# Layer-start rescheduling of the GNN pre-LN kernel: LN2 transposed residuals moved from GpSimd to VectorE, with value-weight preparation, query copies and attention-unit steps reordered

A Trainium2 kernel in raw Bass, reviewed for correctness before it was run.

## The reference

~~~python
import numpy as np
import jax
import jax.numpy as jnp
def _softmax(x, axis=-1):
    return jax.nn.softmax(x, axis=axis)
def _gelu(x):
    return jax.nn.gelu(x, approximate=True)
def _silu(x):
    return jax.nn.silu(x)
def _sigmoid(x):
    return jax.nn.sigmoid(x)
def _layernorm(x, axis=-1, eps=1e-05):
    m = jnp.mean(x, axis=axis, keepdims=True)
    v = jnp.var(x, axis=axis, keepdims=True)
    return (x - m) / jnp.sqrt(v + eps)
def _scatter_add(tgt, idx, src, axis=0):
    return tgt.at[idx].add(src)
def _segment_sum(src, seg, n):
    return jax.ops.segment_sum(src, seg, n)
kernel_name = 'mk_gnn_preln_d1_gnn_r16_673c24'
def setup_inputs(seed: int=0):
    np.random.seed(seed)
    _w = jnp.asarray
    def _rec_inputs():
        import jax
        import jax.numpy as jnp
        _gk = jax.random.key(seed)
        x = 7.22e-05 + 1 * jax.random.normal(jax.random.fold_in(_gk, 1), (1024, 512), jnp.float32)
        src = jax.random.randint(jax.random.fold_in(_gk, 2), (16384,), 0, 1024, jnp.int32)
        dst = jax.random.randint(jax.random.fold_in(_gk, 3), (16384,), 0, 1024, jnp.int32)
        _o = jnp.argsort(dst, stable=True)
        src = src[_o]
        dst = dst[_o]
        return (x, src, dst)
    x, src, dst = _rec_inputs()
    def _L0_gnn_setup():
        import jax, jax.numpy as jnp
        import numpy as np
        N, D, BS, M, DC, H, DH, L, E = (1024, 512, 16, 256, 512, 8, 64, 4, 16384)
        EPS = 1e-05
        def _ln(x, w, b):
            mu = jnp.mean(x, -1, keepdims=True)
            var = jnp.var(x, -1, keepdims=True)
            return (x - mu) * jax.lax.rsqrt(var + EPS) * w + b
        def _gcn(x, src, dst, W, b, n):
            deg = jax.ops.segment_sum(jnp.ones_like(src, dtype=x.dtype), dst, num_segments=n)
            dinv = jnp.where(deg > 0, deg ** (-0.5), 0.0)
            norm = dinv[src] * dinv[dst]
            h = x @ W
            out = jax.ops.segment_sum(h[src] * norm[:, None], dst, num_segments=n)
            return out + b
        def _attn(xf, cond, Wq, Wk, Wv, Wo):
            n, d = xf.shape
            xb = xf.reshape(BS, n // BS, d)
            q = (xb @ Wq).reshape(BS, -1, H, DH)
            k = (cond @ Wk).reshape(BS, -1, H, DH)
            v = (cond @ Wv).reshape(BS, -1, H, DH)
            att = jnp.einsum('bnhd,bmhd->bhnm', q, k) * DH ** (-0.5)
            w = jax.nn.softmax(att, axis=-1)
            o = jnp.einsum('bhnm,bmhd->bnhd', w, v).reshape(BS, -1, H * DH)
            return (o @ Wo).reshape(n, d)
        key = jax.random.key(seed)
        ks = jax.random.split(key, 24)
        s = lambda fi, fo: (2.0 / (fi + fo)) ** 0.5
        inp = {'x': jax.random.normal(ks[0], (N, D), jnp.float32), 'edge_index': jax.random.randint(ks[1], (2, E), 0, N, jnp.int64), 'cond': jax.random.normal(ks[2], (BS, M, DC), jnp.float32), 'bn_w': jnp.ones((D,), jnp.float32), 'bn_b': jnp.zeros((D,), jnp.float32), 'gcn_in_w': jax.random.normal(ks[3], (D, D), jnp.float32) * s(D, D), 'gcn_in_b': jnp.zeros((D,), jnp.float32), 'gcn_out_w': jax.random.normal(ks[4], (D, D), jnp.float32) * s(D, D), 'gcn_out_b': jnp.zeros((D,), jnp.float32), 'Wq': jax.random.normal(ks[5], (L, D, H * DH), jnp.float32) * s(D, H * DH), 'Wk': jax.random.normal(ks[6], (L, DC, H * DH), jnp.float32) * s(DC, H * DH), 'Wv': jax.random.normal(ks[7], (L, DC, H * DH), jnp.float32) * s(DC, H * DH), 'Wo': jax.random.normal(ks[8], (L, H * DH, D), jnp.float32) * s(H * DH, D), 'ln2_w': jnp.ones((L, D), jnp.float32), 'ln2_b': jnp.zeros((L, D), jnp.float32), 'ln3_w': jnp.ones((L, D), jnp.float32), 'ln3_b': jnp.zeros((L, D), jnp.float32), 'geglu_w': jax.random.normal(ks[9], (L, D, 8 * D), jnp.float32) * s(D, 8 * D), 'geglu_b': jnp.zeros((L, 8 * D), jnp.float32), 'ffo_w': jax.random.normal(ks[10], (L, 4 * D, D), jnp.float32) * s(4 * D, D), 'ffo_b': jnp.zeros((L, D), jnp.float32)}
        return inp
    _L0_gnn_all = _L0_gnn_setup()
    _L0_gnn_in = {k: v for k, v in _L0_gnn_all.items() if k in ('cond', 'bn_w', 'bn_b', 'gcn_in_w', 'gcn_in_b', 'gcn_out_w', 'gcn_out_b', 'Wq', 'Wk', 'Wv', 'Wo', 'ln2_w', 'ln2_b', 'ln3_w', 'ln3_b', 'geglu_w', 'geglu_b', 'ffo_w', 'ffo_b')}
    del _L0_gnn_all
    return {'x': x, 'src': src, 'dst': dst, 'L0_gnn_cond': _L0_gnn_in['cond'], 'L0_gnn_bn_w': _L0_gnn_in['bn_w'], 'L0_gnn_bn_b': _L0_gnn_in['bn_b'], 'L0_gnn_gcn_in_w': _L0_gnn_in['gcn_in_w'], 'L0_gnn_gcn_in_b': _L0_gnn_in['gcn_in_b'], 'L0_gnn_gcn_out_w': _L0_gnn_in['gcn_out_w'], 'L0_gnn_gcn_out_b': _L0_gnn_in['gcn_out_b'], 'L0_gnn_Wq': _L0_gnn_in['Wq'], 'L0_gnn_Wk': _L0_gnn_in['Wk'], 'L0_gnn_Wv': _L0_gnn_in['Wv'], 'L0_gnn_Wo': _L0_gnn_in['Wo'], 'L0_gnn_ln2_w': _L0_gnn_in['ln2_w'], 'L0_gnn_ln2_b': _L0_gnn_in['ln2_b'], 'L0_gnn_ln3_w': _L0_gnn_in['ln3_w'], 'L0_gnn_ln3_b': _L0_gnn_in['ln3_b'], 'L0_gnn_geglu_w': _L0_gnn_in['geglu_w'], 'L0_gnn_geglu_b': _L0_gnn_in['geglu_b'], 'L0_gnn_ffo_w': _L0_gnn_in['ffo_w'], 'L0_gnn_ffo_b': _L0_gnn_in['ffo_b']}
def reference(x, src, dst, L0_gnn_cond, L0_gnn_bn_w, L0_gnn_bn_b, L0_gnn_gcn_in_w, L0_gnn_gcn_in_b, L0_gnn_gcn_out_w, L0_gnn_gcn_out_b, L0_gnn_Wq, L0_gnn_Wk, L0_gnn_Wv, L0_gnn_Wo, L0_gnn_ln2_w, L0_gnn_ln2_b, L0_gnn_ln3_w, L0_gnn_ln3_b, L0_gnn_geglu_w, L0_gnn_geglu_b, L0_gnn_ffo_w, L0_gnn_ffo_b):
    import jax
    import jax.numpy as jnp
    def _L0_gnn_ref(x, edge_index, cond, bn_w, bn_b, gcn_in_w, gcn_in_b, gcn_out_w, gcn_out_b, Wq, Wk, Wv, Wo, ln2_w, ln2_b, ln3_w, ln3_b, geglu_w, geglu_b, ffo_w, ffo_b):
        import jax, jax.numpy as jnp
        import numpy as np
        N, D, BS, M, DC, H, DH, L, E = (1024, 512, 16, 256, 512, 8, 64, 4, 16384)
        EPS = 1e-05
        def _ln(x, w, b):
            mu = jnp.mean(x, -1, keepdims=True)
            var = jnp.var(x, -1, keepdims=True)
            return (x - mu) * jax.lax.rsqrt(var + EPS) * w + b
        def _gcn(x, src, dst, W, b, n):
            deg = jax.ops.segment_sum(jnp.ones_like(src, dtype=x.dtype), dst, num_segments=n)
            dinv = jnp.where(deg > 0, deg ** (-0.5), 0.0)
            norm = dinv[src] * dinv[dst]
            h = x @ W
            out = jax.ops.segment_sum(h[src] * norm[:, None], dst, num_segments=n)
            return out + b
        def _attn(xf, cond, Wq, Wk, Wv, Wo):
            n, d = xf.shape
            xb = xf.reshape(BS, n // BS, d)
            q = (xb @ Wq).reshape(BS, -1, H, DH)
            k = (cond @ Wk).reshape(BS, -1, H, DH)
            v = (cond @ Wv).reshape(BS, -1, H, DH)
            att = jnp.einsum('bnhd,bmhd->bhnm', q, k) * DH ** (-0.5)
            w = jax.nn.softmax(att, axis=-1)
            o = jnp.einsum('bhnm,bmhd->bnhd', w, v).reshape(BS, -1, H * DH)
            return (o @ Wo).reshape(n, d)
        n = x.shape[0]
        loops = jnp.arange(n)
        src = jnp.concatenate([edge_index[0], loops])
        dst = jnp.concatenate([edge_index[1], loops])
        x_in = x
        mu = jnp.mean(x, 0)
        var = jnp.var(x, 0)
        h = (x - mu) * jax.lax.rsqrt(var + EPS) * bn_w + bn_b
        h = _gcn(h, src, dst, gcn_in_w, gcn_in_b, n)
        for i in range(L):
            a = _attn(_ln(h, ln2_w[i], ln2_b[i]), cond, Wq[i], Wk[i], Wv[i], Wo[i])
            h = h + a
            u = _ln(h, ln3_w[i], ln3_b[i]) @ geglu_w[i] + geglu_b[i]
            val, gate = jnp.split(u, 2, axis=-1)
            f = val * jax.nn.gelu(gate, approximate=False)
            h = h + f @ ffo_w[i] + ffo_b[i]
        h = _gcn(h, src, dst, gcn_out_w, gcn_out_b, n)
        return h + x_in
    edge_index = jnp.stack([src, dst])
    h = jnp.maximum(_layernorm(x, axis=-1), 0.0)
    x = x + _L0_gnn_ref(h, edge_index, L0_gnn_cond, L0_gnn_bn_w, L0_gnn_bn_b, L0_gnn_gcn_in_w, L0_gnn_gcn_in_b, L0_gnn_gcn_out_w, L0_gnn_gcn_out_b, L0_gnn_Wq, L0_gnn_Wk, L0_gnn_Wv, L0_gnn_Wo, L0_gnn_ln2_w, L0_gnn_ln2_b, L0_gnn_ln3_w, L0_gnn_ln3_b, L0_gnn_geglu_w, L0_gnn_geglu_b, L0_gnn_ffo_w, L0_gnn_ffo_b)
    return x
_drawn_inputs = setup_inputs
def setup_inputs(seed=0):
    import zlib
    import numpy as np
    out = dict(_drawn_inputs(seed))
    spreads = {'L0_gnn_bn_w': (1.0, 0.6),
     'L0_gnn_bn_b': (0.0, 0.1),
     'L0_gnn_gcn_in_b': (0.0, 0.1),
     'L0_gnn_gcn_out_b': (0.0, 0.1),
     'L0_gnn_ln2_w': (1.0, 0.6),
     'L0_gnn_ln2_b': (0.0, 0.8),
     'L0_gnn_ln3_w': (1.0, 0.584),
     'L0_gnn_ln3_b': (0.0, 0.406),
     'L0_gnn_geglu_b': (0.0, 0.1),
     'L0_gnn_ffo_b': (0.0, 0.1)}
    factors = {}
    for name, (base, spread) in spreads.items():
        noise = np.random.default_rng([zlib.crc32(name.encode()), seed]).standard_normal(out[name].shape)
        drawn = base * np.exp(spread * noise) if base else spread * noise
        out[name] = jnp.asarray(drawn.astype(out[name].dtype))
    for name, factor in factors.items():
        out[name] = (out[name] * factor).astype(out[name].dtype)
    return out
~~~

## The kernel before

This version passed the check below.

Parts that the change does not touch are left out, as marked.

~~~python
import concourse.bass as bass
from concourse import mybir
from contextlib import ExitStack
def gnn_preln_kernel(
    nc: bass.Bass,
    x: bass.AP,
    src: bass.AP,
    dst: bass.AP,
    condT: bass.AP,
    pieces: bass.AP,
    cols: bass.AP,
    rows: bass.AP,
    out: bass.AP,
):
    f32 = mybir.dt.float32
    f32r = mybir.dt.float32r
    f16 = mybir.dt.float16
    i32 = mybir.dt.int32
    i16 = mybir.dt.int16
    ALU = mybir.AluOpType
    ACT = mybir.ActivationFunctionType
    AX = mybir.AxisListType
    P = 128
    N, D = x.shape
    NT, KC = N // P, D // P
    GROUPS = condT.shape[0]
    M = condT.shape[3] // 2
    PAIRS = 4
    E = src.shape[0] * src.shape[1]
    CHUNKS = E // P
    HALF = N // 2
    DRAM_FIRST, DRAM_LAYER = 10, 32
    L = (pieces.shape[0] - DRAM_FIRST) // DRAM_LAYER
    UNITS = GROUPS * PAIRS
    MG = 8
    PIECES = 28
    FIRST_PIECES = 6
    BLOCKS = 7
    STEPS = 7
    SETS = 2 * (MG - 1)
    A11, A12, A22, S1, S2, S3, S4 = range(7)
    A21 = S1
    DOWN_PIECE = [2, 5, 8, 12, 15, 19, 22, 25]
    KEY_PIECE, VALUE_PIECE = [11, 18], [26, 27]
    PLAIN_PIECES = [0, 1] + DOWN_PIECE
    LAST_PIECE = FIRST_PIECES + PIECES * L - 2
    STEP_WEIGHTS = (A11, S2, S1, A12, S4, S3, A22)
    COL = {"bn_w": 0, "bn_b": 4, "ln2_w": 8, "ln2_b": 24, "ln3_w": 40, "ln3_b": 56, "geglu_b": 72}
    EPS = 1e-5
    FLUSHES = 3
    FLUSH = (CHUNKS + NT - 1) // FLUSHES
    SLOTS = CHUNKS + NT
    RING = 8
    HEAVY, PICKS = 1024.0, 32
    G_FIRST, G_STEP = 15, 14
    APART_BY_VECTOR = 9
    OPEN_KS, OPEN_TILES = 2, 4
    G_GROUPS = [(t, k) for t in range(8) for k in range(4) if t >= OPEN_TILES or k >= OPEN_KS]
    G_AT = {G_FIRST - 3 + 9 * n // 2: one for n, one in enumerate(G_GROUPS)}
    G_DONE = [at for at, (t, k) in G_AT.items() if k == 3]
    DIGIT, MID_LOW, MID_HIGH = 5776.0, 2880.0, 2880.0
    SHIFT, MINUS = 545.0, -238.5
    ROUND = 1.5 * 2.0 ** 23
    FAR = 2.0 ** 14
    DECODE_AT = 11
    ALL_BY_SCALAR = 14 * RING
    FILLS = 12
    Q_SCALE = 0.125
# ... lines 69 to 73 left out
    with ExitStack() as ctx:
        def sb(name, shape, dt, where=ctx):
            return where.enter_context(nc.sbuf_tensor(name, shape, dt))
        def sem(name):
            return ctx.enter_context(nc.semaphore(name))
# ... lines 79 to 112 left out
        def overlay(*uses):
# ... lines 114 to 118 left out
            ctx.enter_context(nc.sbuf_tensor(f"room_of_{uses[0][0][0]}", [P, big], mybir.dt.int8))
# ... lines 120 to 242 left out
        ps = ctx.enter_context(nc.psum_tensor("ps", [P, 8, 512], f32))
        sums = ps[:, :, :].rearrange("p a n -> p (a n)")
        A_BANK, B_BANK, C_BANK, S_BANK, T_BANK, PV_BANK, X_BANK, Y_BANK = range(8)
        pick, lo_c, xs_c = (pick0, pick1), (lo_c0, lo_c1), (xs_c0, xs_c1)
        pos, chunk_up = ps[:, 3, 0:CHUNKS], ps[:, 3, CHUNKS:2 * CHUNKS]
        at_s = nc.dram_tensor("at_s", [P, NT * N], f32, kind="Internal").ap()
        pick_s = nc.dram_tensor("pick_s", [P, NT * PICKS], f32, kind="Internal").ap()
        low_s = nc.dram_tensor("low_s", [PICKS, N], f32, kind="Internal").ap()
        cb_s = nc.dram_tensor("cb_s", [GROUPS, BLOCKS, P, 4 * M], f32, kind="Internal").ap()
        TAIL_ORDER = (4, 5, 6, 7, 0, 1, 2, 3)
# ... lines 253 to 315 left out
        KEYS_IN = [2, 4]
# ... lines 317 to 324 left out
        KEYS, VALUES = 0, 1
# ... lines 326 to 355 left out
        KV_LATER = ((0, 1), (1, 1), (1, 0))
# ... lines 357 to 393 left out
        T_TILES = (slice(0, 3), slice(3, 4))
        pre = full[:, 0, :]
        pre_5 = full[:, 1, :]
        FIRST = 4
# ... lines 398 to 400 left out
        FIRST_BANK = (4, 5, 6, 7)
        T2_ORDER = (0, 1, 2, 3), (0, 1, 3, 2)
        def t2_place(use, k):
            return FIRST * use + T2_ORDER[use].index(k)
        def t2_bank(use, k):
# ... lines 406 to 409 left out
        def _(sp):
# ... lines 411 to 453 left out
            def layer(l, first=False, last=False):
# ... lines 455 to 465 left out
                if first:
                    for g in range(1, GROUPS):
                        for j in range(BLOCKS):
                            sp.wait_ge(c_lo, BLOCKS * g + j + 1)
                            sp.dma_start(cb_s[g, j], cond_block_bits(j)).then_inc(cb_out, 16)
                        if g + 1 < GROUPS:
# ... lines 472 to 502 left out
                sp.dma_start(bias_row[:, :], rows[bass.ds(2 + l, 1), :].partition_broadcast(P)).then_inc(row_in, 16)
                sp.wait_ge(w_ok, FIRST_PIECES + PIECES * l + DOWN_PIECE[MG - 1] + 1)
                if not last:
                    for k in range(2):
# ... lines 507 to 528 left out
            sp.wait_ge(raw_in, 16 * GROUPS)
            sp.wait_ge(cb_out, 16 * BLOCKS * GROUPS)
            sp.wait_ge(at_out, 32)
            sp.wait_ge(low_out, 32)
        @block.gpsimd
        def _(pool):
# ... lines 535 to 593 left out
            def first_rsqrt(use):
                pool.wait_ge(first_ln, (2 * FIRST + 1) * (use + 1))
                pool.tensor_tensor(first_rstd, first_veps, mhalf[:, 0:FIRST], ALU.pow).then_inc(first_rs, 1)
            def attn_low(kind, k, l):
                n = attn_piece(kind, k, l)
                hi, lo = attn_place(0, kind, k), attn_place(1, kind, k)
# ... lines 600 to 604 left out
            def cond_sum(g, n):
# ... lines 606 to 613 left out
                else:
                    pool.wait_ge(c_sum, 4 * g + 2)
                    pool.wait_ge(c_lo, BLOCKS * g + 1)
                pool.tensor_tensor(out, a, b, ALU.subtract).then_inc(c_sum, 1)
            def cond_low(g, j):
                pool.wait_ge(c_hi, BLOCKS * g + j + 1)
                pool.tensor_tensor(cb[:, j, 1], cond_source(g, j), bits(cb[:, j, 0]), ALU.subtract).then_inc(c_lo, 1)
            def wq_low(l, half):
# ... lines 622 to 626 left out
            def wo_low(l, half):
                k = slice(2 * half, 2 * half + 2)
                pool.wait_ge(whole_hi_ok, 4 * l + half + 3)
                pool.tensor_tensor(flat(wo_lo[:, k, :]), flat(wo_raw[:, k, :]), flat(bits(wo_hi[:, k, :])),
                                   ALU.subtract).then_inc(whole_ok, 1)
            def kv_low(l, t, kind, n):
                pool.wait_ge(kv_hi, 3 * kv_set(l, t, kind) + n + 1)
                pool.tensor_tensor(kv_place(1, kind, *KV_LATER[n]), kv_temp(n), bits(kv_place(0, kind, *KV_LATER[n])),
# ... lines 635 to 649 left out
            pool.wait_ge(a_low, NT + 1)
            attn_low(KEYS, 0, 0)
            for n in range(3):
                cond_sum(0, n)
            attn_low(KEYS, 1, 0)
            for half in range(2):
                wq_low(0, half)
            cond_low(0, 0)
            cond_sum(0, 3)
            cond_low(0, 1)
            first_rsqrt(0)
            pool.wait_ge(z2_ok, FIRST)
            for j in range(2, BLOCKS):
                cond_low(0, j)
            for l in range(L):
                def first_x2_low(use, k):
                    pool.wait_ge(full2_ok, 2 * FIRST * l + t2_place(use, k) + 1)
                    pool.wait_ge(x2_hi_ok, 2 * FIRST * l + t2_place(use, k) + 1)
                    pool.tensor_tensor(xT2_lo[:, k, :], z3[:, FIRST * use + k, :], bits(xT2_hi[:, k, :]), ALU.subtract)\
                        .then_inc(x2_ok, 1)
                def x3_low(t):
                    r = slice(t % 4 * P, (t % 4 + 1) * P)
                    pool.wait_ge(x3_hi_ok, NT * l + t + 1)
                    for ks in (slice(0, 2), slice(2, KC)):
                        last = pool.tensor_tensor(xT3_lo[t // 4][:, ks, r],
                                                  z3[:, t, :].rearrange("p (k n) -> p k n", n=P)[:, ks, :],
                                                  bits(xT3_hi[t // 4][:, ks, r]), ALU.subtract)
                    last.then_inc(x3_ok, 1)
                def f_low(q, s, half, c):
                    pool.wait_ge(f_hi_ok, 32 * l + 4 * q + s + 1)
                    pool.tensor_tensor(f_lo[q % 2][:, c, half * HALF:(half + 1) * HALF], ff[:, s % 2, :],
                                       bits(f_hi[q % 2][:, c, half * HALF:(half + 1) * HALF]),
# ... lines 682 to 685 left out
                def ahead_low(q):
                    if l < L - 1:
                        attn_low(KEYS, q, l + 1)
                    else:
                        r = KEY_PIECE[q]
# ... lines 691 to 697 left out
                    if not full_set:
                        pool.wait_ge(s_ok, 4 * (short_set(l, q, c) + 1))
                    pool.wait_ge(a_hi_ok, SETS * l + 2 * (q - 1) + c + 1)
                    pool.tensor_tensor(lo[:, 0:3, :], stage[:, r % 2, 256:1024].rearrange("p (b n) -> p b n", n=256),
                                       bits(hi[:, 0:3, :]), ALU.subtract)
                    pool.wait_ge(w_hi_ok, FIRST_PIECES + PIECES * l + r + 1)
                    if full_set:
                        pool.tensor_tensor(lo[:, A21, :], stage[:, r % 2, 0:256], bits(hi[:, A21, :]),
                                           ALU.subtract).then_inc(w_ok, 1)
                    else:
                        pool.tensor_tensor(lo[:, 3:7, :], sums_s[:, :, :], bits(hi[:, 3:7, :]),
                                           ALU.subtract).then_inc(w_ok, 1)
                for k in range(2):
                    first_x2_low(0, k)
                kv_low(l, 0, KEYS, 0)
                first_rsqrt(2 * l + 1)
                pool.wait_ge(z2_ok, 2 * FIRST * l + 2 * FIRST)
                if l == 0:
                    pool.wait_ge(agg_mm, NT)
                    pool.wait_ge(low_out, 32)
                zero_q()
                for k in range(2):
                    first_x2_low(1, k)
                for n in range(1, 3):
                    kv_low(l, 0, KEYS, n)
                if l == 0:
                    attn_low(VALUES, 0, 0)
                attn_low(VALUES, 1, l)
                if l == 0:
                    for n in range(3):
                        cond_sum(1, n)
                def value_units(t):
                    g, last = t + 1, t == GROUPS - 1
                    if l == 0 and not last:
                        cond_low(g, 0)
                        cond_sum(g, 3)
                        cond_low(g, 1)
                    if last:
                        up_low(0)
                        up_low(1)
                    kv_low(l, t, VALUES, 0)
                    kv_low(l, t, VALUES, 1)
                    if l == 0 and not last:
                        cond_low(g, 2)
                        cond_low(g, 3)
                    if last:
                        x3_low(0)
                        x3_low(1)
                def key_units(t):
                    g, last = t + 1, t == GROUPS - 1
                    kv_low(l, t, VALUES, 2)
                    if l == 0 and not last:
                        cond_low(g, 4)
                    if t and not last:
                        rsqrt(GROUPS * l + t - 1)
                    if l == 0 and not last:
                        cond_low(g, 5)
                        cond_low(g, 6)
                    if t == 0:
                        wo_low(l, 0)
                    if not last:
                        kv_low(l, t + 1, KEYS, 0)
                        kv_low(l, t + 1, KEYS, 1)
                    if t == 0:
                        wo_low(l, 1)
                    if not last:
                        kv_low(l, t + 1, KEYS, 2)
                    if l == 0 and t < GROUPS - 2:
                        for n in range(3):
# ... lines 767 to 802 left out
        def _(act):
# ... lines 804 to 806 left out
            def cond_high(g, j):
                if j == 0:
                    wait_apart(act, raw_in, 16 * g + 16)
                    if g:
                        wait_apart(act, cb_out, 16 * BLOCKS * g)
                if j in (1, 5, 6):
                    act.wait_ge(c_sum, 4 * g + {1: 2, 5: 3, 6: 4}[j])
                act.activation(cb[:, j, 0], cond_source(g, j), ACT.Copy).then_inc(c_hi, 1)
            def attn_high(kind, k, l):
                n = attn_piece(kind, k, l)
                hi = attn_place(0, kind, k)
# ... lines 818 to 986 left out
            for l in range(L):
# ... lines 988 to 1006 left out
                def cond_block(t, j):
                    act.wait_ge(step_mm, STEPS * kv_set(0, t, VALUES) + j + 1)
                    cond_high(t + 1, j)
                def first_x2_high(use, k):
                    act.wait_ge(full2_ok, 2 * FIRST * l + t2_place(use, k) + 1)
                    act.activation(xT2_hi[:, k, :], z3[:, FIRST * use + k, :], ACT.Copy).then_inc(x2_hi_ok, 1)
                def q_copy(use, p):
                    act.wait_ge(q_mm, 2 * FIRST * l + FIRST * use + p + 1)
                    act.activation(z3[:, FIRST * use:FIRST * use + FIRST, p * P:(p + 1) * P],
# ... lines 1016 to 1132 left out
                    pT_high(u + 1)
                    if not last:
                        kv_high(t + 1, KEYS, 2)
                    else:
                        x3_high(5)
                act.activation(exp_table[:, :], mhalf[:, 0:1], ACT.Exp)
                kv_first(0, KEYS)
                for k in range(KC):
                    first_x2_high(0, k)
                kv_11_high(0, KEYS)
                q_copy(0, 0)
                kv_high(0, KEYS, 0)
                for p in range(1, 3):
                    q_copy(0, p)
                if l == 0:
                    attn_high(VALUES, 0, 0)
                q_copy(0, 3)
                for k in T2_ORDER[1]:
                    first_x2_high(1, k)
                for n in range(1, 3):
                    kv_high(0, KEYS, n)
                act.wait_ge(qb_zero, 3 * l + 3)
                for i in range(2):
                    q_high(0, i)
                if l == 0:
                    attn_high(VALUES, 1, 0)
                for p in range(PAIRS):
                    q_copy(1, p)
                for t in range(GROUPS):
                    value_units(t)
                    key_units(t)
# ... lines 1164 to 1173 left out
                def ahead_high(q):
                    act.wait_ge(u_mm, 6 * l + 4)
                    if l < L - 1:
                        attn_high(KEYS, q, l + 1)
                    else:
                        piece_high(KEY_PIECE[q], gcn_place(0, q))
                def blocks_high(q, c):
                    r = set_piece(q, c)
                    wait_apart(act, set_in[c], 64 * ((MG - 1) * l + q))
                    if (q, c) == (2, 0):
                        act.wait_ge(u_mm, 6 * l + 6)
# ... lines 1185 to 1247 left out
                p1_copy(1, 1)
                for q in range(1, MG):
                    if q > 1:
                        p1_copy(q, 0)
# ... lines 1252 to 1258 left out
                    if q == 1:
                        down_high(q)
                    if q + 1 < MG:
                        blocks_high(q + 1, 0)
                    set_gelu(q, 1, 0)
                    if q + 1 < MG:
                        sums_high(q + 1, 0)
                    f_high(q, 2, 1, 1)
                    set_gelu(q, 1, 1)
                    f_high(q, 3, 0, 1)
                    if q + 1 < MG:
                        blocks_high(q + 1, 1)
                        sums_high(q + 1, 1)
                    if q in KEYS_IN:
                        ahead_high(KEYS_IN.index(q))
                wait_apart(act, block_mm, 7 * (short_set(l, MG - 1, 1) + 1))
                if l < L - 1:
                    attn_high(VALUES, 0, l + 1)
                    wq_high(l + 1)
                    attn_high(VALUES, 1, l + 1)
            for t in TAIL_ORDER:
                act.wait_ge(h_ffo, 64 * L - NT + t + 1)
                act.activation(xs_hi[:, t, :], h[:, t, :], ACT.Identity, scale=dinv[:, t:t + 1]).then_inc(xs_hi_ok, 1)
            act.wait_ge(qb_zero, 2 * L + 2)
            for t in range(NT):
                act.wait_ge(x_in[t // (NT // 2)], 32)
                act.activation(z_end(t), x_end(t), ACT.Identity, scale=x_rstd[:, t:t + 1], bias=x_nm[:, t:t + 1])\
                    .then_inc(x_end_ok, 1)
            for n in range(NT):
                act.wait_ge(agg_mm, NT + n + 1)
                act.activation(yT_of(0, n), ps[:, n, :], ACT.Copy).then_inc(y_hi, 1)
        @block.vector
        def _(dve):
# ... lines 1292 to 1376 left out
            def scatter(c):
# ... lines 1378 to 1382 left out
                dve.tensor_scalar(oh_d[:, c % RING, 2 * P:4 * P].bitcast(f32), lane_of, lane[:, c:c + 1],
                                  pay_word[:, c:c + 1], ALU.is_equal, ALU.mult).then_inc(oh_ok, 1)
            def attn_sums(kind, k, l):
                n, at = attn_piece(kind, k, l), 4 * attn_number(kind, k, l)
                a21, a11, a12, a22 = (stage[:, n % 2, 256 * m:256 * m + 256] for m in range(4))
# ... lines 1388 to 1517 left out
            def pick_rows():
                dve.wait_ge(seat_ok, 1)
                dve.wait_ge(iota_ok, 4)
                dve.tensor_tensor(pick[0][:, :, :], seats[:, :].unsqueeze(1).broadcast_to([P, NT, PICKS]),
                                  seat[:, :].unsqueeze(2).broadcast_to([P, NT, PICKS]), ALU.is_equal)\
                    .then_inc(pick_ok, 1)
            def take_picked(use, n):
                dve.wait_ge(pick_mm, 3 * use + n + 1)
                out = lo_c[use][0:PICKS, (n - 1) * HALF:n * HALF] if n else xs_c[use][0:PICKS, :]
# ... lines 1527 to 1540 left out
            for t in range(2):
                at_low(t)
            dve.wait_ge(a_hi, NT)
            dve.tensor_scalar(heavy[:, :], rows_sum[:, :], HEAVY, None, ALU.is_ge).then_inc(heavy_ok, 1)
            at_low(2)
            dve.wait_ge(order_mm, 1)
            dve.wait_ge(heavy_ok, 1)
            dve.scalar_tensor_tensor(seat[:, :], ps[:, NT - 1, 0:NT], 1.0, heavy[:, :], ALU.add, ALU.mult)\
                .then_inc(seat_ok, 1)
            pick_rows()
            for t in range(3, NT):
                at_low(t)
            attn_sums(KEYS, 1, 0)
            for n in range(3):
                take_picked(0, n)
            def gcn_out(use, t):
                if use:
                    dve.wait_ge(g_mm, NT + t + 1)
                    dve.wait_ge(x1_ok, NT + t + 1)
                    dve.scalar_tensor_tensor(h[:, t, :], ps[:, t, :], dinv[:, t:t + 1], z_end(t),
                                             ALU.mult, ALU.add).then_inc(res_ok, 1)
                else:
                    dve.wait_ge(agg_mm, t + 1)
                    dve.scalar_tensor_tensor(h[:, t, :], ps[:, t, :], dinv[:, t:t + 1], bias_row[:, :],
                                             ALU.mult, ALU.add).then_inc(gcn_ok, 1)
            def hs_low(t):
                dve.wait_ge(xs_hi_ok, NT + TAIL_ORDER.index(t) + 1)
# ... lines 1568 to 1572 left out
            def gcn_end():
                for t in TAIL_ORDER:
                    hs_low(t)
                for t in range(NT):
                    dve.wait_ge(x_end_ok, t + 1)
                    dve.scalar_tensor_tensor(z_end(t), z_end(t), 0.0, x_end(t), ALU.max, ALU.add).then_inc(x1_ok, 1)
                take_picked(1, 0)
                dve.wait_ge(row_in, 16 * (L + 3))
                for t in range(NT):
# ... lines 1582 to 1621 left out
            for l in range(L):
# ... lines 1623 to 1634 left out
                def kv_11_low(t, kind):
                    dve.wait_ge(kv_11_hi, kv_set(l, t, kind) + 1)
                    dve.tensor_tensor(kv_place(1, kind, 0, 0), kv_bank(A_BANK), bits(kv_place(0, kind, 0, 0)),
                                      ALU.subtract).then_inc(kv_11, 1)
                def kv_late(t, kind, which):
                    n = kv_set(l, t, kind)
                    bank, other = ((C_BANK, kv_2), (B_BANK, kv_5), (B_BANK, kv_2))[which]
# ... lines 1642 to 1645 left out
                def first_x2_full(use, k):
                    wait_apart(dve, t2_mm, 2 * FIRST * l + t2_place(use, k) + 1)
                    dve.tensor_scalar(z3[:, FIRST * use + k, :], ps[:, t2_bank(use, k), :],
                                      cols_sb[:, bass.ds(COL["ln2_w"] + KC * l + k, 1)],
                                      cols_sb[:, bass.ds(COL["ln2_b"] + KC * l + k, 1)],
                                      ALU.mult, ALU.add).then_inc(full2_ok, 1)
                def first_x2_low(use, k):
                    wait_apart(dve, full2_ok, 2 * FIRST * l + t2_place(use, k) + 1)
                    dve.wait_ge(x2_hi_ok, 2 * FIRST * l + t2_place(use, k) + 1)
                    dve.tensor_tensor(xT2_lo[:, k, :], z3[:, FIRST * use + k, :], bits(xT2_hi[:, k, :]), ALU.subtract)\
                        .then_inc(x2_ok, 1)
                def q_low(t, i):
                    dve.wait_ge(qb_hi_ok, kv_set(l, t, i) + 1)
                    for e in range(2):
# ... lines 1660 to 1665 left out
                def o_part(u, p):
# ... lines 1667 to 1674 left out
                    last.then_inc(o_part_ok, 1)
                def o_low(g):
                    dve.wait_ge(o_hi_ok, g + 1)
                    dve.tensor_tensor(oT_lo[:, :, :], o_full[:, :, :], bits(oT_hi[:, :, :]), ALU.subtract)\
# ... lines 1679 to 1683 left out
                def softmax(u):
                    dve.wait_ge(exp_ok, u + 1)
                    dve.reciprocal(rinv[:, :], rsum[:, :]).then_inc(rinv_ok, 1)
                def pT_low(u):
                    dve.wait_ge(pT_hi_ok, u + 1)
                    dve.tensor_tensor(pT[:, u % 2, :, 1, :], ps[:, T_BANK, :].rearrange("p (c n) -> p c n", n=P),
                                      bits(pT[:, u % 2, :, 0, :]), ALU.subtract)\
                        .then_inc(pT_ok, 1)
                def residual(g, k):
# ... lines 1693 to 1695 left out
                    norm_stats(k, [h[:, g, :]])
                def z3_of(g, k):
                    norm_wait(k)
                    dve.tensor_scalar(z3[:, g, :], h[:, g, :], mv[:, 0:1], rstd[:, 0:1],
                                      ALU.subtract, ALU.mult).then_inc(z3_ok, 1)
                def add_bias(g):
                    dve.wait_ge(z3_ok, GROUPS * l + g + 1)
                    dve.tensor_tensor(h[:, g, :], h[:, g, :], bias_row[:, :], ALU.add).then_inc(h_bias, 1)
                def x3_low(t):
                    r = slice(t % 4 * P, (t % 4 + 1) * P)
                    wait_apart(dve, x3_hi_ok, NT * l + t + 1)
                    wait_apart(dve, x3_ok, 2 + NT * l + t)
                    dve.tensor_tensor(xT3_lo[t // 4][:, :, r], z3[:, t, :].rearrange("p (k n) -> p k n", n=P),
                                      bits(xT3_hi[t // 4][:, :, r]), ALU.subtract).then_inc(x3_ok, 1)
                def value_units(t):
                    u = UNITS * l + PAIRS * t
                    softmax(u)
                    kv_two(t, VALUES)
                    if t > 1:
                        add_bias(t - 2)
                    if t:
                        o_part(u - 2, 2)
                    kv_five(t, VALUES)
                    kv_11_low(t, VALUES)
                    maxima(u + 1)
                    kv_late(t, VALUES, 0)
                    softmax(u + 1)
                    kv_late(t, VALUES, 1)
                    pT_low(u)
                    if t:
                        o_part(u - 1, 3)
                        q_low(t, 1)
                    kv_late(t, VALUES, 2)
                    maxima(u + 2)
                    pT_low(u + 1)
                def key_units(t):
                    u, last = UNITS * l + PAIRS * t + 2, t == GROUPS - 1
                    softmax(u)
                    if t:
                        o_low(GROUPS * l + t - 1)
                    if not last:
                        kv_two(t + 1, KEYS)
                    o_part(u - 2, 0)
                    if not last:
                        kv_five(t + 1, KEYS)
                    if t:
                        residual(t - 1, GROUPS * l + t - 1)
                    if not last:
                        kv_11_low(t + 1, KEYS)
                    maxima(u + 1)
                    if not last:
                        kv_late(t + 1, KEYS, 0)
                    softmax(u + 1)
                    if not last:
                        kv_late(t + 1, KEYS, 1)
                    pT_low(u)
                    if t:
                        z3_of(t - 1, GROUPS * l + t - 1)
                    o_part(u - 1, 1)
                    if last:
                        x3_low(2)
                        x3_low(3)
                        o_part(u, 2)
                        x3_low(4)
                    else:
                        q_low(t + 1, 0)
                        kv_late(t + 1, KEYS, 2)
                        maxima(u + 2)
                    pT_low(u + 1)
                    if last:
                        o_part(u + 1, 3)
                        x3_low(5)
                        o_low(GROUPS * l + t)
                kv_two(0, KEYS)
                for k in range(KC):
                    first_x2_full(0, k)
                kv_five(0, KEYS)
                for k in range(2, KC):
                    first_x2_low(0, k)
                kv_11_low(0, KEYS)
                kv_late(0, KEYS, 0)
                for t in range(FIRST):
                    first_stats_of(2 * l + 1, t)
                first_aggregates(2 * l + 1)
                first_z2(2 * l + 1, range(FIRST))
                if l == 0:
                    attn_sums(VALUES, 0, 0)
                for k in T2_ORDER[1][:3]:
                    first_x2_full(1, k)
                kv_late(0, KEYS, 1)
                first_x2_full(1, 2)
                for k in T2_ORDER[1][2:]:
                    first_x2_low(1, k)
                kv_late(0, KEYS, 2)
                for i in range(2):
                    q_low(0, i)
                if l == 0:
                    attn_sums(VALUES, 1, 0)
                maxima(UNITS * l)
                dve.wait_ge(row_in, 16 * l + 48)
                for t in range(GROUPS):
                    value_units(t)
                    key_units(t)
                def value_bias(q, c):
                    return cols_sb[:, bass.ds(COL["geglu_b"] + 32 * l + 2 * q + c, 1)]
                def mlp_step(s):
                    n = 32 * l + s
                    dve.wait_ge(f_ok, n + 1)
                    dve.wait_ge(gel_ok, n + 1)
                    dve.scalar_tensor_tensor(ff[:, s % 2, :], ps[:, step_bank(0, 0, s, 0), :], value_bias(0, s % 2),
                                             gel[:, s % 2, :], ALU.add, ALU.mult).then_inc(ff_ok, 1)
# ... lines 1807 to 1822 left out
                def weight_sums(q, c):
# ... lines 1824 to 1827 left out
                    if c == 0 and q - 2 in KEYS_IN:
                        before_it = KEY_PIECE[KEYS_IN.index(q - 2)]
                    wait_apart(dve, set_in[c], 64 * ((MG - 1) * l + q))
                    dve.wait_ge(w_ok, FIRST_PIECES + PIECES * l + before_it + 1)
                    dve.tensor_tensor(s1, a21, a22, ALU.add).then_inc(s_ok, 1)
# ... lines 1833 to 1886 left out
                add_bias(NT - 2)
                x3_low(NT - 2)
                t_sums(0, (1,))
                residual(NT - 1, GROUPS * l + NT - 1)
                z3_of(NT - 1, GROUPS * l + NT - 1)
                mlp_step(0)
                t_sums(0, (3,))
                t_low(1, 0)
                x3_low(NT - 1)
                mlp_step(1)
                t_sums(0, (2,))
# ... lines 1898 to 1910 left out
                for q in range(1, MG):
                    if q > 1:
                        set_first(q, 0)
                        set_last(q, 0)
                    set_first(q, 1)
                    if q + 1 < MG:
                        weight_sums(q + 1, 0)
                    set_last(q, 1)
                    add_down(q - 1, range(3))
                    if q + 1 < MG:
                        weight_sums(q + 1, 1)
                    elif l < L - 1:
                        attn_sums(VALUES, 0, l + 1)
                    add_down(q - 1, range(3, NT))
                    if q == MG - 1 and l < L - 1:
                        attn_sums(VALUES, 1, l + 1)
                    if q in KEYS_IN and l < L - 1:
                        attn_sums(KEYS, KEYS_IN.index(q), l + 1)
                add_down(MG - 1, range(NT))
                wait_apart(dve, h_ffo, 64 * l + 64)
            gcn_end()
        @block.tensor
        def _(pe):
            def product(bank, steps, first=True, last=True):
                n = len(steps)
                for i, (l_hi, l_lo, r_hi, r_lo) in enumerate(steps):
                    pe.matmul(bank, l_hi, r_hi, start=(first and i == 0), stop=False)
                    pe.matmul(bank, l_hi, r_lo, start=False, stop=False)
# ... lines 1939 to 2124 left out
            for l in range(L):
                def kv_step(t, kind, j):
                    n = kv_set(l, t, kind)
                    if kind == KEYS and l == 0:
                        pe.wait_ge(c_lo, BLOCKS * t + j + 1)
                    elif kind == KEYS and j in (0, 4):
                        pe.wait_ge(cb_in[j // 4], (64, 48)[j // 4] * (GROUPS * (l - 1) + t + 1))
# ... lines 2132 to 2218 left out
                def q_product(use, p):
                    if p == 0:
                        pe.wait_ge(x2_ok, 2 * FIRST * l + FIRST * use + FIRST)
                    if p == 0 and use == 0:
                        pe.wait_ge(whole_ok, 4 * l + 2)
# ... lines 2224 to 2329 left out
                def key_units(t):
                    u, last = UNITS * l + PAIRS * t + 2, t == GROUPS - 1
                    if not last:
                        kv_step(t + 1, KEYS, 0)
                        kv_step(t + 1, KEYS, 1)
                    pv_product(u - 2, t, 0)
                    if t:
                        wo_product(GROUPS * l + t - 1)
                    if not last:
                        kv_step(t + 1, KEYS, 2)
                        kv_step(t + 1, KEYS, 3)
                    else:
                        pe.wait_ge(w_ok, FIRST_PIECES + PIECES * l + 2)
# ... lines 2343 to 2347 left out
                    if not last:
                        kv_step(t + 1, KEYS, 4)
                        kv_step(t + 1, KEYS, 5)
                    pv_product(u - 1, t, 1)
                    if not last:
                        kv_step(t + 1, KEYS, 6)
                    else:
                        mlp_product(0, 0, 0, 1, slice(0, 2 * P))
# ... lines 2356 to 2361 left out
                    else:
                        pv_product(u + 1, t, 3)
                pe.wait_ge(w_ok, attn_piece(KEYS, 1, l) + 1)
                for j in range(2):
                    kv_step(0, KEYS, j)
                first_t2(0)
                for j in range(2, 5):
                    kv_step(0, KEYS, j)
                for p in range(3):
                    q_product(0, p)
                first_t2(1, T2_ORDER[1][:3])
                q_product(0, 3)
                kv_step(0, KEYS, 5)
                first_t2(1, T2_ORDER[1][3:])
                kv_step(0, KEYS, 6)
                for p in range(PAIRS):
                    q_product(1, p)
                s_product(UNITS * l, 0, 0)
                pe.wait_ge(w_ok, attn_piece(VALUES, 1, l) + 1)
                for t in range(GROUPS):
                    value_units(t)
                    key_units(t)
                def down_product(q):
                    pe.wait_ge(w_ok, FIRST_PIECES + PIECES * l + DOWN_PIECE[q] + 1)
                    pe.wait_ge(f_ok, 2 + 32 * l + 4 * q + 4)
                    if q < MG - 1:
                        pe.wait_ge(ff_ok, 32 * l + 4 * q + 6)
                    for t in range(NT):
                        if q == MG - 1 and t < 4:
                            pe.wait_ge(h_ffo, 64 * l + 8 * q - 3 + t)
                        elif q < MG - 1 and t == 4:
                            pe.wait_ge(ff_ok, 32 * l + 4 * q + 8)
                        r = slice(t * P, (t + 1) * P)
# ... lines 2395 to 2416 left out
                down_product(0)
                for q in range(2, MG):
                    for c in range(2):
                        set_product(q, c)
# ... lines 2421 to 2473 left out
def _arrays(inputs):
    import numpy as np
    a = {n.replace("L0_gnn_", ""): np.asarray(v) for n, v in inputs.items()}
    D = a["x"].shape[1]
    P, L = 128, a["Wq"].shape[0]
# ... lines 2479 to 2495 left out
def kernel(**inputs):
# ... lines 2497 to 2501 left out
    for name, a in _arrays(inputs).items():
        a = np.ascontiguousarray(a)
        arrays[f"in_{name}"] = a
        args.append(nc.dram_tensor(f"in_{name}", a.shape, mybir.dt.from_np(a.dtype), kind="ExternalInput").ap())
    n, d = inputs["x"].shape
    args.append(nc.dram_tensor("out", (n, d), mybir.dt.float32, kind="ExternalOutput").ap())
# ... lines 2508 to 2511 left out
~~~

## The change

The change takes the `xT2_lo` subtractions away from GpSimd, so VectorE computes all four k slices of both halves and GpSimd only waits on `x2_ok` before it resumes its own work. For later layers, the sums and high parts of the second value-weight piece move from the end of the previous layer into the start of the layer that uses them. ScalarE interleaves query copies with the second half's high parts, and TensorE issues the last two key steps together. Inside the attention units, `pT_low`, `q_low`, `o_low` and `z3_of` are issued earlier so that consumers wait less.

~~~diff
--- before.py
+++ after.py
@@ -658,16 +658,14 @@
             cond_sum(0, 3)
             cond_low(0, 1)
             first_rsqrt(0)
             pool.wait_ge(z2_ok, FIRST)
-            for j in range(2, BLOCKS):
+            for j in range(2, 5):
+                cond_low(0, j)
+            pool.wait_ge(x2_ok, FIRST)
+            for j in range(5, BLOCKS):
                 cond_low(0, j)
             for l in range(L):
-                def first_x2_low(use, k):
-                    pool.wait_ge(full2_ok, 2 * FIRST * l + t2_place(use, k) + 1)
-                    pool.wait_ge(x2_hi_ok, 2 * FIRST * l + t2_place(use, k) + 1)
-                    pool.tensor_tensor(xT2_lo[:, k, :], z3[:, FIRST * use + k, :], bits(xT2_hi[:, k, :]), ALU.subtract)\
-                        .then_inc(x2_ok, 1)
                 def x3_low(t):
                     r = slice(t % 4 * P, (t % 4 + 1) * P)
                     pool.wait_ge(x3_hi_ok, NT * l + t + 1)
                     for ks in (slice(0, 2), slice(2, KC)):
@@ -706,23 +704,20 @@
                                            ALU.subtract).then_inc(w_ok, 1)
                     else:
                         pool.tensor_tensor(lo[:, 3:7, :], sums_s[:, :, :], bits(hi[:, 3:7, :]),
                                            ALU.subtract).then_inc(w_ok, 1)
-                for k in range(2):
-                    first_x2_low(0, k)
-                kv_low(l, 0, KEYS, 0)
                 first_rsqrt(2 * l + 1)
                 pool.wait_ge(z2_ok, 2 * FIRST * l + 2 * FIRST)
                 if l == 0:
                     pool.wait_ge(agg_mm, NT)
                     pool.wait_ge(low_out, 32)
+                kv_low(l, 0, KEYS, 0)
                 zero_q()
-                for k in range(2):
-                    first_x2_low(1, k)
+                pool.wait_ge(x2_ok, 2 * FIRST * l + 2 * FIRST)
+                if l == 0:
+                    attn_low(VALUES, 0, 0)
                 for n in range(1, 3):
                     kv_low(l, 0, KEYS, n)
-                if l == 0:
-                    attn_low(VALUES, 0, 0)
                 attn_low(VALUES, 1, l)
                 if l == 0:
                     for n in range(3):
                         cond_sum(1, n)
@@ -1141,15 +1136,15 @@
                     first_x2_high(0, k)
                 kv_11_high(0, KEYS)
                 q_copy(0, 0)
                 kv_high(0, KEYS, 0)
-                for p in range(1, 3):
-                    q_copy(0, p)
-                if l == 0:
-                    attn_high(VALUES, 0, 0)
+                q_copy(0, 1)
+                attn_high(VALUES, int(l > 0), l)
+                q_copy(0, 2)
+                for k in T2_ORDER[1][:3]:
+                    first_x2_high(1, k)
                 q_copy(0, 3)
-                for k in T2_ORDER[1]:
-                    first_x2_high(1, k)
+                first_x2_high(1, 2)
                 for n in range(1, 3):
                     kv_high(0, KEYS, n)
                 act.wait_ge(qb_zero, 3 * l + 3)
                 for i in range(2):
@@ -1274,9 +1269,8 @@
                 wait_apart(act, block_mm, 7 * (short_set(l, MG - 1, 1) + 1))
                 if l < L - 1:
                     attn_high(VALUES, 0, l + 1)
                     wq_high(l + 1)
-                    attn_high(VALUES, 1, l + 1)
             for t in TAIL_ORDER:
                 act.wait_ge(h_ffo, 64 * L - NT + t + 1)
                 act.activation(xs_hi[:, t, :], h[:, t, :], ACT.Identity, scale=dinv[:, t:t + 1]).then_inc(xs_hi_ok, 1)
             act.wait_ge(qb_zero, 2 * L + 2)
@@ -1549,11 +1543,12 @@
                 .then_inc(seat_ok, 1)
             pick_rows()
             for t in range(3, NT):
                 at_low(t)
+            for n in range(2):
+                take_picked(0, n)
             attn_sums(KEYS, 1, 0)
-            for n in range(3):
-                take_picked(0, n)
+            take_picked(0, 2)
             def gcn_out(use, t):
                 if use:
                     dve.wait_ge(g_mm, NT + t + 1)
                     dve.wait_ge(x1_ok, NT + t + 1)
@@ -1713,85 +1708,90 @@
                     kv_two(t, VALUES)
                     if t > 1:
                         add_bias(t - 2)
                     if t:
+                        q_low(t, 1)
                         o_part(u - 2, 2)
                     kv_five(t, VALUES)
                     kv_11_low(t, VALUES)
+                    pT_low(u)
                     maxima(u + 1)
                     kv_late(t, VALUES, 0)
                     softmax(u + 1)
                     kv_late(t, VALUES, 1)
-                    pT_low(u)
                     if t:
                         o_part(u - 1, 3)
-                        q_low(t, 1)
                     kv_late(t, VALUES, 2)
+                    pT_low(u + 1)
                     maxima(u + 2)
-                    pT_low(u + 1)
                 def key_units(t):
                     u, last = UNITS * l + PAIRS * t + 2, t == GROUPS - 1
+                    if last:
+                        o_low(GROUPS * l + t - 1)
                     softmax(u)
-                    if t:
+                    if t and not last:
                         o_low(GROUPS * l + t - 1)
                     if not last:
                         kv_two(t + 1, KEYS)
                     o_part(u - 2, 0)
                     if not last:
+                        q_low(t + 1, 0)
                         kv_five(t + 1, KEYS)
                     if t:
                         residual(t - 1, GROUPS * l + t - 1)
                     if not last:
                         kv_11_low(t + 1, KEYS)
+                    pT_low(u)
+                    if t:
+                        z3_of(t - 1, GROUPS * l + t - 1)
                     maxima(u + 1)
+                    if last:
+                        x3_low(2)
+                        x3_low(3)
                     if not last:
                         kv_late(t + 1, KEYS, 0)
                     softmax(u + 1)
                     if not last:
                         kv_late(t + 1, KEYS, 1)
-                    pT_low(u)
-                    if t:
-                        z3_of(t - 1, GROUPS * l + t - 1)
                     o_part(u - 1, 1)
                     if last:
-                        x3_low(2)
-                        x3_low(3)
                         o_part(u, 2)
                         x3_low(4)
                     else:
-                        q_low(t + 1, 0)
                         kv_late(t + 1, KEYS, 2)
+                    pT_low(u + 1)
+                    if not last:
                         maxima(u + 2)
-                    pT_low(u + 1)
-                    if last:
+                    else:
                         o_part(u + 1, 3)
                         x3_low(5)
                         o_low(GROUPS * l + t)
                 kv_two(0, KEYS)
                 for k in range(KC):
                     first_x2_full(0, k)
                 kv_five(0, KEYS)
-                for k in range(2, KC):
+                for k in range(KC):
                     first_x2_low(0, k)
                 kv_11_low(0, KEYS)
                 kv_late(0, KEYS, 0)
                 for t in range(FIRST):
                     first_stats_of(2 * l + 1, t)
                 first_aggregates(2 * l + 1)
+                attn_sums(VALUES, int(l > 0), l)
                 first_z2(2 * l + 1, range(FIRST))
-                if l == 0:
-                    attn_sums(VALUES, 0, 0)
                 for k in T2_ORDER[1][:3]:
                     first_x2_full(1, k)
-                kv_late(0, KEYS, 1)
+                for k in T2_ORDER[1][:2]:
+                    first_x2_low(1, k)
                 first_x2_full(1, 2)
                 for k in T2_ORDER[1][2:]:
                     first_x2_low(1, k)
-                kv_late(0, KEYS, 2)
-                for i in range(2):
-                    q_low(0, i)
+                for n in range(1, 3):
+                    kv_late(0, KEYS, n)
+                q_low(0, 0)
                 if l == 0:
                     attn_sums(VALUES, 1, 0)
+                q_low(0, 1)
                 maxima(UNITS * l)
                 dve.wait_ge(row_in, 16 * l + 48)
                 for t in range(GROUPS):
                     value_units(t)
@@ -1921,10 +1921,8 @@
                         weight_sums(q + 1, 1)
                     elif l < L - 1:
                         attn_sums(VALUES, 0, l + 1)
                     add_down(q - 1, range(3, NT))
-                    if q == MG - 1 and l < L - 1:
-                        attn_sums(VALUES, 1, l + 1)
                     if q in KEYS_IN and l < L - 1:
                         attn_sums(KEYS, KEYS_IN.index(q), l + 1)
                 add_down(MG - 1, range(NT))
                 wait_apart(dve, h_ffo, 64 * l + 64)
@@ -2370,11 +2368,11 @@
                 for p in range(3):
                     q_product(0, p)
                 first_t2(1, T2_ORDER[1][:3])
                 q_product(0, 3)
-                kv_step(0, KEYS, 5)
                 first_t2(1, T2_ORDER[1][3:])
-                kv_step(0, KEYS, 6)
+                for j in range(5, BLOCKS):
+                    kv_step(0, KEYS, j)
                 for p in range(PAIRS):
                     q_product(1, p)
                 s_product(UNITS * l, 0, 0)
                 pe.wait_ge(w_ok, attn_piece(VALUES, 1, l) + 1)
~~~

## The check

The check is the build for the chip, then a run in the instruction-level simulator with its race detector on. The run must end, and the outputs must be finite and agree with the reference within bounds. The ways it can end:

A. it passes
B. a data race: two accesses to the same memory (SBUF, PSUM or DRAM) that nothing orders, a PSUM bank conflict among them
C. a semaphore race: a wait that different increments can meet, or an increment or clear that is not ordered with a wait and can change what the wait sees
D. deadlock or hang: instructions wait on each other for ever, whether the build finds the cycle, the simulator stops, or the run times out
E. NaN or inf turns up in an output or on the way
F. wrong values: finite, but they differ from the reference by more than the check allows
G. a read of memory that was never written or still holds another tile's data, or an access out of bounds
H. the build refuses the kernel: no space, an operand or instruction that the hardware rules do not allow, or a check of the builder such as low-precision accumulation
I. the chip stops the program with an error

## The review, before the run

**1. `xT2_hi` and `xT2_lo`, shared by both halves (least trusted).**
- Both halves write the same storage. `first_x2_high(use, k)` writes `xT2_hi[:, k, :]` and `first_x2_low` writes `xT2_lo[:, k, :]`. Only the source `z3[:, FIRST * use + k, :]` depends on `use`.
- The half-0 reader is `q_product(0, p)`. It needs all four k slices, since its wait at p = 0 is for `2 * FIRST * l + FIRST * use + FIRST`.
- TensorE order is `q_product(0, 0..2)`, `first_t2(1, T2_ORDER[1][:3])`, `q_product(0, 3)`, `first_t2(1, [2])`. So three half-1 transposes finish before the last half-0 reader runs.

The old ScalarE order was `q_copy(0, 3)` and then every `first_x2_high(1, k)`. The `q_mm >= 8l + 4` wait in `q_copy(0, 3)` was what kept half-1 writes behind `q_product(0, 3)`.

The new order is `q_copy(0, 2)`, then `first_x2_high(1, k)` for k = 0, 1, 3, then `q_copy(0, 3)`. With l = 0:
- ScalarE has seen `q_mm >= 3`, which covers `q_product(0, 2)` only.
- `first_x2_high(1, 0)` waits `full2_ok >= 5`.
- That comes from `first_x2_full(1, 0)`, which waits `t2_mm >= 5`.
- That comes from the first transpose of `first_t2(1, ...)`, issued before `q_product(0, 3)`.
- For k = 1 and 3 the values are 6 and 7, also issued earlier.

No link in this chain lies after `q_product(0, 3)`. ScalarE may therefore overwrite `xT2_hi[:, 0, :]`, `[:, 1, :]` and `[:, 3, :]` while TensorE is reading half 0 from them, or before it does. The Trainium skill's Big Picture page says engines run independent streams ordered only by semaphores, so TensorE program order does not help.

VectorE inherits the hole. `first_x2_low(1, 0)` and `(1, 1)` wait on `full2_ok` and `x2_hi_ok`, and neither now implies `q_mm >= 4`. Slice k = 2 is still protected, because its high part follows `q_copy(0, 3)`. A race detector should report this in layer 0; without one, the last head pair's queries would mix the two halves.

**2. `z3` reuse: safe.** `q_copy(0, p)` overwrites `z3[:, 0:4, ...]`, which the half-0 lows read. It waits on `q_mm`, which follows `x2_ok >= 8l + 4`, so all four lows are done.

**3. `x2_ok` counts: safe.** There are four increments per half, eight per layer, now all from VectorE. The waits are for 4, `8l + 8` and TensorE's `8l + 4` and `8l + 8`. `x2_hi_ok` follows `t2_place`: 0, 1, 3, 2 on both engines.

**4. New GpSimd waits: no cycle found.**
- `c_lo` reaches 5 before `pool.wait_ge(x2_ok, FIRST)`. TensorE needs only steps 0 to 4 before `q_product(0, 0)`.
- Steps 5 and 6 now follow all half-1 transposes, so moving `kv_late(0, KEYS, 1)` after `first_x2_full(1, 2)` closes no loop.
- The later `kv_low(l, 0, KEYS, 0)` needs `z2_ok`, and VectorE's `first_z2` precedes `kv_late` 1 and 2.

**5. Value weights: consistent.** `attn_sums` and `attn_high` keep the order VALUES 0, then VALUES 1. GpSimd already ran `attn_low(VALUES, 1, l)` at layer start, and TensorE waits for that piece only after `s_product`. In layer 0, `q_low(0, 0)` needs only the first `q_high`, which precedes `attn_high(VALUES, 1, 0)`.

**6. Attention units: not fully closed.** `pT_low(u)` now precedes `maxima(u + 1)`, and `q_low(t + 1, 0)` precedes `kv_five`. If ScalarE ran the next `exp` before `pT_high(u)` or `q_high(t + 1, 0)`, this would hang. That order is in elided lines. It is reached only after the conflict in point 1.

**7. Shapes, dtypes and numerics.** The moved subtraction has the same operands on VectorE. Its two SBUF inputs span the same partitions. No new space is allocated.

A 4%, B 85%, C 1%, D 5%, E 1%, F 3%, G 0.5%, H 0.4%, I 0.1%.
Forecast: B.

## The result

The version failed with a data race.

~~~text
RaceCondition: Single-core race (core 0)
WRITE(wv_hi) without proper synchronization with prior op READ(raw0) which is Pool instruction #54, but this WRITE is only synchronized with Pool instructions through #53.
Prior Instruction I-1094 :  PL TensorTensor wait:S[c_hi]>=6 out=[dt.float32r@cb_set+5632:[[7168, 128], [1, 512]]] in=[dt.float32@raw0_set+256:[[2048, 128], [512, 2], [1, 256]], dt.float32@cb_set+5120:[[7168, 128], [1, 512]]] op=AluOpType.subtract  update:S[c_lo]++1
Current Instruction I-3116 : ACT Activation out=[dt.float32r@wv_hi_set:[[3584, 128], [1, 768]]] in=[dt.float32@stage_set+256:[[2048, 128], [1, 768]], 0, 1, 0] func=ActivationFunctionType.Copy 
~~~

## The repair

A later version passed the same check. Against the failing version:

~~~diff
--- before.py
+++ after.py
@@ -1132,24 +1132,26 @@
                         x3_high(5)
                 act.activation(exp_table[:, :], mhalf[:, 0:1], ACT.Exp)
                 kv_first(0, KEYS)
                 for k in range(KC):
                     first_x2_high(0, k)
                 kv_11_high(0, KEYS)
                 q_copy(0, 0)
                 kv_high(0, KEYS, 0)
                 q_copy(0, 1)
+                if l == 0:
+                    act.wait_ge(c_lo, BLOCKS)
                 attn_high(VALUES, int(l > 0), l)
                 q_copy(0, 2)
-                for k in T2_ORDER[1][:3]:
+                act.wait_ge(q_mm, 2 * FIRST * l + FIRST)
+                for k in T2_ORDER[1]:
                     first_x2_high(1, k)
                 q_copy(0, 3)
-                first_x2_high(1, 2)
                 for n in range(1, 3):
                     kv_high(0, KEYS, n)
                 act.wait_ge(qb_zero, 3 * l + 3)
                 for i in range(2):
                     q_high(0, i)
                 if l == 0:
                     attn_high(VALUES, 1, 0)
                 for p in range(PAIRS):
                     q_copy(1, p)
@@ -1738,28 +1740,27 @@
                         kv_five(t + 1, KEYS)
                     if t:
                         residual(t - 1, GROUPS * l + t - 1)
                     if not last:
                         kv_11_low(t + 1, KEYS)
                     pT_low(u)
                     if t:
                         z3_of(t - 1, GROUPS * l + t - 1)
                     maxima(u + 1)
-                    if last:
-                        x3_low(2)
-                        x3_low(3)
                     if not last:
                         kv_late(t + 1, KEYS, 0)
                     softmax(u + 1)
                     if not last:
                         kv_late(t + 1, KEYS, 1)
                     o_part(u - 1, 1)
                     if last:
+                        x3_low(2)
+                        x3_low(3)
                         o_part(u, 2)
                         x3_low(4)
                     else:
                         kv_late(t + 1, KEYS, 2)
                     pT_low(u + 1)
                     if not last:
                         maxima(u + 2)
                     else:
                         o_part(u + 1, 3)
~~~

## Which parts matter

Each of these was run through the same check:

- only the part of the repair at lines 1141 to 1146 (from `attn_high(VALUES, int(l > 0), l)`) of the failing version: deadlocked ("DeadlockException: Deadlock detected! / simulate(): machine quiescent with 48 timeline(s) still parked — deadlock: /   core 0 I-1405: parked on SemWait { wait: SyncWait { sync_type: semaphore, id: 158, ant_name: Some("ln"), wait_mode: sem_ge_imm, wait_value: Some(24), wait_reg: None }, receive_overhead_ns: 35 }")
- only the part of the repair at lines 1747 to 1749 (from `if last:`) of the failing version: failed with a data race, as before
- only the part of the repair at lines 1757 to 1757 (from `o_part(u, 2)`) of the failing version: failed with a data race, as before
- the repair without its part at lines 1141 to 1146 (from `attn_high(VALUES, int(l > 0), l)`) of the failing version: failed with a data race, as before
- the repair without its part at lines 1747 to 1749 (from `if last:`) of the failing version: deadlocked ("DeadlockException: Deadlock detected! / simulate(): machine quiescent with 48 timeline(s) still parked — deadlock: /   core 0 I-1405: parked on SemWait { wait: SyncWait { sync_type: semaphore, id: 158, ant_name: Some("ln"), wait_mode: sem_ge_imm, wait_value: Some(24), wait_reg: None }, receive_overhead_ns: 35 }")
- the repair without its part at lines 1757 to 1757 (from `o_part(u, 2)`) of the failing version: deadlocked ("DeadlockException: Deadlock detected! / simulate(): machine quiescent with 33 timeline(s) still parked — deadlock: /   core 0 I-1405: parked on SemWait { wait: SyncWait { sync_type: semaphore, id: 158, ant_name: Some("ln"), wait_mode: sem_ge_imm, wait_value: Some(24), wait_reg: None }, receive_overhead_ns: 35 }")

## Why

**The reported race.**
- The prior instruction waits `S[c_hi]>=6` and increments `c_lo`. In `cond_low(g, j)` the wait is `BLOCKS * g + j + 1`, so 6 gives g = 0, j = 5. It is `cond_low(0, 5)`, reading group 0's condition data in `raw0`.
- The current instruction is a ScalarE Copy from `stage` into `wv_hi`. In layer 0 that matches `attn_high(VALUES, int(l > 0), l)`, the value weights' high part.
- The message itself shows that `wv_hi` and `raw0` share bytes. The overlay lines that arrange it are left out.

**Why it passed before.** GpSimd ran `cond_low(0, 2)` to `cond_low(0, 6)`, then `first_x2_low(0, 0)` and `(0, 1)`. VectorE did the other two slices. TensorE's `q_product(0, 0)` waits for `x2_ok` = 4, which needed both GpSimd increments. `q_copy` then waits on `q_mm`. So ScalarE reached `attn_high(VALUES, 0, 0)` only after GpSimd had passed `cond_low(0, 6)`.

**What the change did.** All four half-0 lows now run on VectorE, so `x2_ok` = 4 no longer shows that GpSimd is past `cond_low(0, 6)`. GpSimd now itself waits, `pool.wait_ge(x2_ok, FIRST)`, before `cond_low(0, 5)`. What ScalarE still learns comes through TensorE's `kv_step(0, KEYS, 4)`, which waits `c_lo >= 5`: `cond_low(0, 4)` is done. That fits "only synchronized with Pool instructions through #53", with `cond_low(0, 5)` as #54. The fourth `x2_ok` releases both sides: GpSimd to read `raw0`, and TensorE, then `q_copy`, then the overwrite.

**The repair.** `act.wait_ge(c_lo, BLOCKS)` in layer 0 makes ScalarE wait for seven `c_lo` increments. These are `cond_low(0, 0)` to `cond_low(0, 6)`, so the last group-0 low read has finished. This is a cure: it adds the missing order between the two engines.

The same part adds `act.wait_ge(q_mm, 2 * FIRST * l + FIRST)` and regroups the half-1 highs. These lines stand after `attn_high`, so they cannot order the reported write. They close the `xT2_hi` overwrite that the review described. The two waits were never run apart, so no run shows that second conflict being reported.

**A second fault behind the race.** With lines 1141 to 1146 repaired alone, the race is gone and the run deadlocks. In the last key unit VectorE ran `x3_low(2)` and `x3_low(3)` before `softmax(u + 1)` and `o_part(u - 1, 1)`. The repair puts them after both, where the passing version had them.
- Waiter: VectorE at an early `x3_low`, on `x3_hi_ok` or on `x3_ok`.
- What it waits for must depend on `softmax(u + 1)` or `o_part(u - 1, 1)`, which stand later in VectorE's order. The ScalarE and TensorE lines that would show this link are left out.

The runs agree. Without the removal at 1747 to 1749 the early calls remain and it deadlocks. Without the insertion at 1757 both calls are gone, their `x3_ok` increments are missing, and it deadlocks with 33 parked timelines instead of 48. Neither VectorE part alone touches the race.

**Not settled.** Which of the two VectorE steps closes the cycle is not shown. The printed `ln` wait for 24 is one of many parked waits, and its increments are left out.

## On a chip

Yes. The Trainium skill's Big Picture page says the engines run in parallel and synchronise only through semaphores, so ScalarE could overwrite `raw0` before GpSimd has read it, and the low part of a condition block would be wrong without an error. The cycle behind it is in the program's own waits, so once past the race a chip would hang too; neither was run on a chip.

## The review in hindsight

The letter was right, but the reported race is not the one the review built its case on. It named `xT2_hi`; the tool named `wv_hi` against `raw0`. The repair's `q_mm` wait agrees with the `xT2_hi` argument, but no run isolates it.

What was missed lies beside point 3, whose counts are right: "`x2_ok` counts: safe. There are four increments per half, eight per layer, now all from VectorE." It counted increments and did not ask what the GpSimd increments had carried. The old GpSimd order showed it: two of the four `x2_ok` increments came after `cond_low(0, 6)`, so `q_mm` told ScalarE that GpSimd was past it. The shared room of `wv_hi` and `raw0` is in left-out lines, so the exact pair could not be read. The loss, ahead of that `attn_high`, of every printed GpSimd-to-ScalarE link past `cond_low(0, 4)` could be.

Point 5, "Value weights: consistent", checked the order of the pieces and not the first write into `wv_hi`.

Point 6 left the attention units open, but over `pT_low` and `q_low`. It never listed `x3_low(2)` and `x3_low(3)` moving ahead of `softmax(u + 1)`, which is where the runs put the deadlock.

## What to carry to other kernels

When an instruction moves to another engine, its semaphore count can stay right while the order it carried is lost. List everything the old engine had finished before that increment, and find a new wait for each buffer that relied on it, overlaid buffers included. A wait moved ahead of steps in its own engine's stream needs the opposite check: whether what it waits for depends on those steps. A checker that stops at the first race can hide a deadlock behind it, as the run with only the race repaired showed.
